# Host-side transposes of targets and projection weights, one expanded-probability buffer, and a re-cut TensorE loop with a reworked tail

A Trainium2 kernel in raw Bass, reviewed for correctness before it was run.

## The reference

~~~python
import numpy as np
import jax
import jax.numpy as jnp
def _softmax(x, axis=-1):
    return jax.nn.softmax(x, axis=axis)
def _gelu(x):
    return jax.nn.gelu(x, approximate=True)
def _silu(x):
    return jax.nn.silu(x)
def _sigmoid(x):
    return jax.nn.sigmoid(x)
def _layernorm(x, axis=-1, eps=1e-05):
    m = jnp.mean(x, axis=axis, keepdims=True)
    v = jnp.var(x, axis=axis, keepdims=True)
    return (x - m) / jnp.sqrt(v + eps)
def _scatter_add(tgt, idx, src, axis=0):
    return tgt.at[idx].add(src)
def _segment_sum(src, seg, n):
    return jax.ops.segment_sum(src, seg, n)
kernel_name = 'mk_rec_standalone_d1_rec_r8_dde62c'
def setup_inputs(seed: int=0):
    np.random.seed(seed)
    _w = jnp.asarray
    def _rec_inputs():
        import jax
        import jax.numpy as jnp
        _rk = jax.random.key(seed)
        r_target_item = -9.80646e-05 + 1.00041 * jax.random.normal(jax.random.fold_in(_rk, 1), (2048, 128), jnp.float32)
        r_history_sequence = -9.97791e-05 + 0.999858 * jax.random.normal(jax.random.fold_in(_rk, 2), (2048, 200, 128), jnp.float32)
        r_mask = jax.random.randint(jax.random.fold_in(_rk, 3), (2048, 200), 0, 2, jnp.int32)
        return (r_target_item, r_history_sequence, r_mask)
    r_target_item, r_history_sequence, r_mask = _rec_inputs()
    def _L0_rec_setup():
        import jax, jax.numpy as jnp
        import numpy as np
        B, S, D = (512, 200, 128)
        A, H = (128, 4)
        HD = A // H
        SCALE = HD ** 0.5
        NEG = -1000000000.0
        key = jax.random.key(seed)
        ks = jax.random.split(key, 7)
        return {'target_item': jax.random.normal(ks[0], (B, D), dtype=jnp.float32), 'history_sequence': jax.random.normal(ks[1], (B, S, D), dtype=jnp.float32), 'mask': jax.random.randint(ks[2], (B, S), 0, 2, dtype=jnp.int32), 'W_q': jax.random.normal(ks[3], (D, A), dtype=jnp.float32) / np.sqrt(D), 'W_k': jax.random.normal(ks[4], (D, A), dtype=jnp.float32) / np.sqrt(D), 'W_v': jax.random.normal(ks[5], (D, A), dtype=jnp.float32) / np.sqrt(D), 'W_o': jax.random.normal(ks[6], (A, D), dtype=jnp.float32) / np.sqrt(A)}
    _L0_rec_all = _L0_rec_setup()
    _L0_rec_in = {k: v for k, v in _L0_rec_all.items() if k in ('W_q', 'W_k', 'W_v', 'W_o')}
    del _L0_rec_all
    return {'r_target_item': r_target_item, 'r_history_sequence': r_history_sequence, 'r_mask': r_mask, 'L0_rec_W_q': _L0_rec_in['W_q'], 'L0_rec_W_k': _L0_rec_in['W_k'], 'L0_rec_W_v': _L0_rec_in['W_v'], 'L0_rec_W_o': _L0_rec_in['W_o']}
def reference(r_target_item, r_history_sequence, r_mask, L0_rec_W_q, L0_rec_W_k, L0_rec_W_v, L0_rec_W_o):
    import jax
    import jax.numpy as jnp
    def _L0_rec_ref(target_item, history_sequence, mask, W_q, W_k, W_v, W_o):
        import jax, jax.numpy as jnp
        import numpy as np
        B, S, D = (512, 200, 128)
        A, H = (128, 4)
        HD = A // H
        SCALE = HD ** 0.5
        NEG = -1000000000.0
        b = target_item.shape[0]
        q = (target_item @ W_q).reshape(b, H, HD)
        k = (history_sequence @ W_k).reshape(b, S, H, HD)
        v = (history_sequence @ W_v).reshape(b, S, H, HD)
        scores = jnp.einsum('bhd,bshd->bhs', q, k) / SCALE
        scores = jnp.where(mask[:, None, :] == 0, NEG, scores)
        attn = jax.nn.softmax(scores, axis=-1)
        out = jnp.einsum('bhs,bshd->bhd', attn, v).reshape(b, A)
        return out @ W_o
    y = _L0_rec_ref(r_target_item, r_history_sequence, r_mask, L0_rec_W_q, L0_rec_W_k, L0_rec_W_v, L0_rec_W_o)
    return y
_drawn_inputs = setup_inputs
def setup_inputs(seed=0):
    import zlib
    import numpy as np
    out = dict(_drawn_inputs(seed))
    spreads = {}
    factors = {}
    for name, (base, spread) in spreads.items():
        noise = np.random.default_rng([zlib.crc32(name.encode()), seed]).standard_normal(out[name].shape)
        drawn = base * np.exp(spread * noise) if base else spread * noise
        out[name] = jnp.asarray(drawn.astype(out[name].dtype))
    for name, factor in factors.items():
        out[name] = (out[name] * factor).astype(out[name].dtype)
    return out
~~~

## The kernel before

This version passed the check below.

~~~python
from contextlib import ExitStack
import concourse.bass as bass
from concourse import mybir
ALU = mybir.AluOpType
ACT = mybir.ActivationFunctionType
AX = mybir.AxisListType
F32 = mybir.dt.float32
I32 = mybir.dt.int32
def target_attention(nc, target, history, mask, w_q, w_k, w_v, w_o, out):
    B, S, D = history.shape
    P = 128
    H = 4
    HD = D // H
    Q = 32
    T = 25
    J = S // T
    A = 4
    B4 = 4
    GROUP = A * B4
    PAIR = 2 * GROUP
    NP = B // PAIR
    RING = 3
    SLOTS = 2 * RING
    ROUND = RING * PAIR
    NR = (NP + RING - 1) // RING
    BLOCKS = 3
    HALVES = ((0, 12), (12, T))
    TQ = 7
    BIG = 3e38
    INV_SCALE = float(HD) ** -0.5
    LOOPS = (NP - 1) // RING - 1
    IDLE_TURNS = 68
    assert D == P and GROUP * J == P and S == T * J and NP == RING * (LOOPS + 1) + 1
    history_v = history.rearrange("b (j t) d -> (b j) t d", t=T)
    with ExitStack() as ctx:
        def sb(name, shape, dt=F32):
            return ctx.enter_context(nc.sbuf_tensor(name, shape, dt))
        def ps(name, shape):
            return ctx.enter_context(nc.psum_tensor(name, shape, F32))
        def sem(name):
            return ctx.enter_context(nc.semaphore(name))
        hist = [sb(f"hist{n}", [P, T, D]) for n in range(SLOTS)]
        blocks = [sb(f"blocks{n}", [P, T, 4, Q]) for n in range(BLOCKS)]
        u_pad = [sb(f"u_pad{n}", [P, 2, B4, 4, Q]) for n in range(RING)]
        p_pad = [sb(f"p_pad{n}", [P, T, 2, Q]) for n in range(RING)]
        mask_sb = [sb(f"mask{n}", [P, S], I32) for n in range(RING)]
        neg_score = [sb(f"neg_score{n}", [P, S]) for n in range(2)]
        bias = [sb(f"bias{n}", [P, S]) for n in range(2)]
        neg_max = sb("neg_max", [P, 1])
        probs = [sb(f"probs{n}", [P, S]) for n in range(2)]
        probs_t = sb("probs_t", [P, TQ, Q])
        row_sum = [sb(f"row_sum{n}", [P, 1]) for n in range(2)]
        inv_sum = sb("inv_sum", [P, 1])
        weights = sb("weights", [P, TQ * Q])
        ctx_sb = sb("ctx_sb", [P, 2, D])
        ctx_t = sb("ctx_t", [P, H, ROUND])
        out_sb = sb("out_sb", [ROUND, D])
        x_sb = sb("x_sb", [ROUND, D])
        x_t = sb("x_t", [P, ROUND])
        u_sb = [sb(f"u_sb{n}", [P, H, ROUND]) for n in range(2)]
        w_in = sb("w_in", [P, 4, P])
        w_t = sb("w_t", [P, 3, P])
        w_qk = sb("w_qk", [P, H, P])
        w_vo = sb("w_vo", [P, H, P])
        ident = sb("ident", [P, P])
        own = sb("own", [P, 8])
        place_sel = sb("place_sel", [P, 4, 2, B4, J])
        par_sel = sb("par_sel", [P, 2, Q])
        ps_s = [ps(f"ps_s{n}", [P, 512]) for n in range(RING)]
        ps_c = [ps(f"ps_c{n}", [P, 512]) for n in range(2)]
        ps_p = ps("ps_p", [P, 512])
        ps_u = ps("ps_u", [P, 512])
        ps_y = ps("ps_y", [P, 512])
        qk_loaded = sem("qk_loaded")
        vo_loaded = sem("vo_loaded")
        x_loaded = sem("x_loaded")
        hist_loaded = [[sem(f"hist_loaded{n}_{h}") for h in range(2)] for n in range(SLOTS)]
        mask_loaded = [sem(f"mask_loaded{n}") for n in range(RING)]
        out_stored = sem("out_stored")
        ident_zero = sem("ident_zero")
        ident_ready = sem("ident_ready")
        u_pad_zero = sem("u_pad_zero")
        weights_zero = sem("weights_zero")
        inv_ready = sem("inv_ready")
        weighted = sem("weighted")
        own_ready = sem("own_ready")
        sel_ready = sem("sel_ready")
        w_t_done = sem("w_t_done")
        w_t_copied = sem("w_t_copied")
        w_v_t_done = sem("w_v_t_done")
        w_v_t_copied = sem("w_v_t_copied")
        w_qk_done = sem("w_qk_done")
        w_qk_copied = sem("w_qk_copied")
        w_vo_done = sem("w_vo_done")
        w_vo_copied = sem("w_vo_copied")
        x_t_done = sem("x_t_done")
        x_t_copied = sem("x_t_copied")
        u_done = sem("u_done")
        u_copied = sem("u_copied")
        u_pad_ready = sem("u_pad_ready")
        turned = sem("turned")
        scores_done = sem("scores_done")
        bias_ready = sem("bias_ready")
        max_ready = sem("max_ready")
        exp_done = sem("exp_done")
        probs_turned = sem("probs_turned")
        placed = sem("placed")
        expanded = sem("expanded")
        ctx_done = sem("ctx_done")
        ctx_copied = sem("ctx_copied")
        ctx_t_done = sem("ctx_t_done")
        ctx_t_copied = sem("ctx_t_copied")
        y_done = sem("y_done")
        y_copied = sem("y_copied")
        block = ctx.enter_context(nc.Block())
        def wait(eng, semaphore, count):
            if not isinstance(count, int) or count > 0:
                eng.wait_ge(semaphore, count)
        def rows_of(rnd):
            return min(ROUND, B - rnd * ROUND)
        @block.sync
        def _(sp):
            for n, w in enumerate((w_q, w_k)):
                sp.dma_start(w_in[:, n, :], w).then_inc(qk_loaded, 16)
            sp.dma_start(x_sb[:, :], target[0:ROUND, :]).then_inc(x_loaded, 16)
            def load_mask(p):
                wait(sp, bias_ready, p - RING + 1)
                rows = mask[p * Q:(p + 1) * Q, :]
                sp.dma_start(mask_sb[p % RING][:, :],
                             rows.unsqueeze(1).broadcast_to([Q, H, S])).then_inc(mask_loaded[p % RING], 16)
            for p in range(NP):
                for h, (t0, t1) in enumerate(HALVES):
                    for i in range(2):
                        g = 2 * p + i
                        wait(sp, ctx_done, 2 * (p - RING) + h + 1)
                        sp.dma_start(
                            hist[g % SLOTS][:, t0:t1, :], history_v[g * P:(g + 1) * P, t0:t1, :],
                        ).then_inc(hist_loaded[g % SLOTS][h], 16)
                    if i == 1 and h == 0 and p == 0:
                        load_mask(0)
                    if i == 1 and h == 0 and p + 1 < NP:
                        load_mask(p + 1)
                    if p == 0 and h == 0 and i == 1:
                        for n, w in ((2, w_v), (3, w_o)):
                            sp.dma_start(w_in[:, n, :], w).then_inc(vo_loaded, 16)
                if (p == 0 or p % RING == 2) and (p + 1) // RING + 1 < NR:
                    r = (p + 1) // RING + 1
                    sp.wait_ge(x_t_done, r)
                    sp.dma_start(x_sb[0:rows_of(r), :],
                                 target[r * ROUND:r * ROUND + rows_of(r), :]).then_inc(x_loaded, 16)
            sp.wait_ge(out_stored, 16 * NR)
        @block.gpsimd
        def _(pool):
            pool.memset(ident[:, :], 0.0).then_inc(ident_zero, 1)
            pool.wait_ge(ident_zero, 1)
            pool.affine_select(out=ident[:, :], in_=ident[:, :], compare_op=ALU.not_equal, fill=1.0,
                               base=0, pattern=[[-1, P]], channel_multiplier=1).then_inc(ident_ready, 1)
            for pad in u_pad:
                pool.memset(pad[:, :, :, :, :], 0.0).then_inc(u_pad_zero, 1)
            pool.memset(weights[:, :], 0.0).then_inc(weights_zero, 1)
            pool.wait_ge(ident_ready, 1)
            for l in range(2):
                pool.tensor_copy(place_sel[:, :, l], ident[:, :].rearrange("p (b x j) -> p x b j", b=B4, x=4),
                                 ).then_inc(sel_ready, 1)
            shares = ident[:, :].rearrange("p (i e r) -> p e i r", i=2, e=2)
            pool.tensor_tensor(par_sel[:, :, :], shares[:, 0], shares[:, 1], ALU.add).then_inc(sel_ready, 1)
            pool.wait_ge(u_pad_zero, RING)
            def spread(p):
                pool.wait_ge(u_copied, p // RING + 1)
                wait(pool, scores_done, 2 * (p - RING) + 2)
                at = (p % RING) * PAIR
                source = u_sb[(p // RING) % 2][:, :, at:at + PAIR].rearrange("p h (i a b) -> p a i b h", i=2, a=A)
                for k in range(4):
                    wait(pool, u_pad_ready, 16 * p + 4 * k)
                    for a in range(A):
                        c = (a + k) % 4
                        pad = u_pad[p % RING][Q * a:Q * a + Q, 0, 0, c, H * a:H * a + H]
                        to = bass.AP(pad.tensor, pad.offset,
                                     [list(pad.ap[0]), [16 * Q + 16, 2], [4 * Q, B4], [1, H]])
                        pool.tensor_copy(to, source[Q * c:Q * c + Q, a]).then_inc(u_pad_ready, 1)
            def mask_bias(p):
                pool.wait_ge(mask_loaded[p % RING], 16 * (p // RING + 1))
                pool.tensor_scalar(bias[p % 2][:, :], mask_sb[p % RING][:, :], 0.0, BIG,
                                   ALU.is_equal, ALU.mult).then_inc(bias_ready, 1)
            pool.wait_ge(sel_ready, 3)
            spread(0)
            spread(1)
            pool.wait_ge(u_pad_ready, 32)
            mask_bias(0)
            mask_bias(1)
            for p in range(NP):
                if p + 2 < NP:
                    pool.wait_ge(bias_ready, p + 2)
                    spread(p + 2)
                    pool.wait_ge(u_pad_ready, 16 * p + 48)
                    pool.wait_ge(max_ready, p + 1)
                    mask_bias(p + 2)
                if p % RING == 2 and p > RING:
                    r = p // RING - 1
                    pool.wait_ge(y_copied, r + 1)
                    pool.dma_start(out[r * ROUND:(r + 1) * ROUND, :], out_sb[:, :]).then_inc(out_stored, 16)
            for r in range(NR - 2, NR):
                pool.wait_ge(y_copied, r + 1)
                pool.dma_start(out[r * ROUND:r * ROUND + rows_of(r), :],
                               out_sb[0:rows_of(r), :]).then_inc(out_stored, 16)
        @block.tensor
        def _(pe):
            pe.wait_ge(ident_ready, 1)
            pe.wait_ge(qk_loaded, 32)
            for n in range(2):
                mm = pe.transpose(ps_p[:, n * P:(n + 1) * P], w_in[:, n, :], ident[:, :])
            mm.then_inc(w_t_done, 1)
            def transpose_target(r):
                wait(pe, u_copied, r)
                pe.wait_ge(x_loaded, 16 * (r + 1))
                pe.transpose(ps_u[:, 0:ROUND], x_sb[:, :], ident[0:ROUND, 0:ROUND]).then_inc(x_t_done, 1)
            def combine(r):
                pe.wait_ge(x_t_copied, r + 1)
                for h in range(H):
                    mm = pe.matmul(ps_u[:, h * ROUND:(h + 1) * ROUND], w_qk[:, h, :], x_t[:, :],
                                   start=True, stop=True)
                mm.then_inc(u_done, 1)
            def scores(p, ring, i):
                pe.wait_ge(turned, 4 * p + i + 3)
                if i == 0:
                    pe.wait_ge(u_pad_ready, 16 * p + 16)
                slot = (2 * ring + i) % BLOCKS
                for c in range(4):
                    for b in range(B4):
                        mm = pe.matmul(
                            ps_s[ring][Q * b:Q * b + Q, 0:S].rearrange("p (t j) -> p t j", j=J),
                            u_pad[ring][:, i, b, c, :],
                            blocks[slot][:, :, c, J * b:J * b + J],
                            start=(i == 0 and c == 0), stop=(i == 1 and c == 3),
                        )
                mm.then_inc(scores_done, 1)
            def place(q):
                pe.wait_ge(probs_turned, q + 1)
                wait(pe, expanded, q)
                for x in range(4):
                    for alpha in range(2):
                        mm = pe.matmul(
                            ps_p[64 * alpha:64 * alpha + 64, 0:4 * TQ * 16].rearrange(
                                "p (q x i r) -> p x q i r", q=TQ, x=4, i=2)[:, x],
                            place_sel[:, x].rearrange("p l b j -> p (l b j)"),
                            probs_t[:, :, :].rearrange("p q (i l r) -> p l q i r", i=2, l=2)[:, alpha],
                            start=True, stop=True,
                        )
                mm.then_inc(placed, 1)
            def context(ring, half):
                t0, t1 = HALVES[half]
                for t in range(t0, t1, 2):
                    for alpha in range(2):
                        rows = slice(64 * alpha, 64 * alpha + 64)
                        for i in range(2):
                            for par in range(min(2, t1 - t)):
                                at = Q * (2 * i + par)
                                mm = pe.matmul(
                                    ps_c[alpha][at:at + Q, 0:D],
                                    p_pad[ring][rows, t + par, i, :],
                                    hist[2 * ring + i][rows, t + par, :],
                                    start=(t == 0), stop=(t + par + 2 >= T),
                                )
                mm.then_inc(ctx_done, 1)
            def turn_context():
                for alpha in range(2):
                    mm = pe.matmul(ps_y[:, 64 * alpha:64 * alpha + 64], ctx_sb[:, alpha, :],
                                   par_sel[:, :, :].rearrange("p i r -> p (i r)"), start=True, stop=True)
                mm.then_inc(ctx_t_done, 1)
            def outputs(q):
                pe.wait_ge(ctx_t_copied, q)
                for h in range(H):
                    mm = pe.matmul(ps_u[0:ROUND, H * ROUND:H * ROUND + D], ctx_t[:, h, :], w_vo[:, h, :],
                                   start=(h == 0), stop=(h == H - 1))
                mm.then_inc(y_done, 1)
            def step(q, ring, r, first=False, ahead=True, targets=True):
                place(q)
                if not first:
                    pe.wait_ge(ctx_copied, 2 * q)
                    turn_context()
                if targets and (ring == 2 or first):
                    transpose_target(r + 2 if ring == 2 else 1)
                if targets and ring == 0 and not first:
                    combine(r + 1)
                if ring == 1 and not (isinstance(r, int) and r == 0):
                    outputs(q - 1)
                if ahead:
                    scores(q + 1, (ring + 1) % RING, 0)
                    pe.wait_ge(expanded, q + 1)
                    scores(q + 1, (ring + 1) % RING, 1)
                else:
                    pe.wait_ge(expanded, q + 1)
                context(ring, 0)
                context(ring, 1)
                if first:
                    combine(1)
            transpose_target(0)
            pe.wait_ge(w_t_copied, 1)
            of_head = (ps_s[0], ps_s[1], ps_s[2], ps_c[0])
            for h in range(H):
                rows = slice(h * HD, (h + 1) * HD)
                pe.matmul(of_head[h][:, 0:P], w_t[rows, 0, :], w_t[rows, 1, :],
                          start=True, stop=True).then_inc(w_qk_done, 1)
            pe.wait_ge(w_qk_copied, 4)
            combine(0)
            pe.wait_ge(sel_ready, 3)
            pe.wait_ge(vo_loaded, 32)
            pe.transpose(ps_p[:, 2 * P:3 * P], w_in[:, 2, :], ident[:, :]).then_inc(w_v_t_done, 1)
            pe.wait_ge(w_v_t_copied, 1)
            for h in range(H):
                rows = slice(h * HD, (h + 1) * HD)
                pe.matmul(of_head[h][:, P:2 * P], w_t[rows, 2, :], w_in[rows, 3, :],
                          start=True, stop=True).then_inc(w_vo_done, 1)
            pe.wait_ge(w_vo_copied, 4)
            for _ in range(IDLE_TURNS):
                pe.transpose(ps_p[:, 0:P], ident[:, :], ident[:, :])
            for i in range(2):
                scores(0, 0, i)
            step(0, 0, 0, first=True)
            step(1, 1, 0)
            with pe.Fori(0, LOOPS) as r:
                step(3 * r + 2, 2, r)
                step(3 * r + 3, 0, r + 1)
                step(3 * r + 4, 1, r + 1)
            step(NP - 2, 2, NR - 2, targets=False)
            step(NP - 1, 0, NR - 1, ahead=False, targets=False)
            outputs(NP - 1)
            pe.wait_ge(ctx_copied, 2 * NP)
            turn_context()
            outputs(NP)
        @block.scalar
        def _(act):
            act.wait_ge(w_t_done, 1)
            act.copy(w_t[:, 0:2, :], ps_p[:, 0:2 * P].rearrange("p (n c) -> p n c", n=2)).then_inc(w_t_copied, 1)
            def copy_target(r):
                act.wait_ge(x_t_done, r + 1)
                wait(act, u_done, r)
                act.copy(x_t[:, :], ps_u[:, 0:ROUND]).then_inc(x_t_copied, 1)
            def copy_combined(r):
                act.wait_ge(u_done, r + 1)
                wait(act, u_pad_ready, 16 * RING * (r - 1))
                act.copy(u_sb[r % 2][:, :, :], ps_u[:, 0:H * ROUND].rearrange("p (h n) -> p h n", h=H)).then_inc(u_copied, 1)
            def exponent(p):
                act.wait_ge(max_ready, p + 1)
                wait(act, weighted, p - 1)
                act.activation(probs[p % 2][:, :], neg_score[p % 2][:, :], ACT.Exp, bias=neg_max[:, 0:1],
                               scale=-1.0, accum_out=row_sum[p % 2][:, 0:1]).then_inc(exp_done, 1)
            def expand(p):
                act.wait_ge(placed, p + 1)
                act.wait_ge(own_ready, 1)
                wait(act, ctx_done, 2 * (p - RING) + 2)
                source = ps_p[:, 0:T * 16].rearrange("p (n l h) -> p l n h", l=2, h=H)
                for k in range(8):
                    op = act.activation(
                        p_pad[p % RING][:, :, :, H * k:H * k + H].rearrange("p t i h -> p (t i) h"),
                        source[:, k // 4], ACT.Copy, scale=own[:, k:k + 1])
                op.then_inc(expanded, 1)
            def finish(p):
                act.wait_ge(ctx_done, 2 * p + 2)
                wait(act, ctx_t_done, p)
                for alpha in range(2):
                    act.copy(ctx_sb[:, alpha, :], ps_c[alpha][:, 0:D]).then_inc(ctx_copied, 1)
            def copy_context(p):
                act.wait_ge(ctx_t_done, p + 1)
                wait(act, y_done, p // RING)
                at = (p % RING) * PAIR
                act.copy(
                    ctx_t[:, :, at:at + PAIR].rearrange("p h (i l n) -> p i l n h", i=2, l=2),
                    ps_y[:, 0:P].rearrange("p (l i n h) -> p i l n h", l=2, i=2, h=H),
                ).then_inc(ctx_t_copied, 1)
            def store(r):
                act.wait_ge(y_done, r + 1)
                wait(act, out_stored, 16 * r)
                act.copy(out_sb[:, :], ps_u[0:ROUND, H * ROUND:H * ROUND + D]).then_inc(y_copied, 1)
            copy_target(0)
            of_head = (ps_s[0], ps_s[1], ps_s[2], ps_c[0])
            for h in range(H):
                act.wait_ge(w_qk_done, h + 1)
                act.mul(w_qk[:, h, :], of_head[h][:, 0:P], -INV_SCALE).then_inc(w_qk_copied, 1)
            copy_combined(0)
            act.wait_ge(w_v_t_done, 1)
            act.copy(w_t[:, 2, :], ps_p[:, 2 * P:3 * P]).then_inc(w_v_t_copied, 1)
            for h in range(H):
                act.wait_ge(w_vo_done, h + 1)
                act.copy(w_vo[:, h, :], of_head[h][:, P:2 * P]).then_inc(w_vo_copied, 1)
            for q in range(NP):
                exponent(q)
                if q >= 1:
                    finish(q - 1)
                expand(q)
                if q >= 1:
                    copy_context(q - 1)
                r = q // RING
                if (q == 0 or q % RING == 2) and (q + 1) // RING + 1 < NR:
                    copy_target((q + 1) // RING + 1)
                if q % RING == 0 and r + 1 < NR:
                    copy_combined(r + 1)
                if q % RING == 1 and r >= 1:
                    store(r - 1)
            finish(NP - 1)
            store(NR - 2)
            copy_context(NP - 1)
            store(NR - 1)
        @block.vector
        def _(dve):
            dve.wait_ge(ident_ready, 1)
            dve.tensor_reduce(own[:, :], ident[:, :].rearrange("p (l k j) -> p k l j", l=2, k=8),
                              AX.XY, ALU.add).then_inc(own_ready, 1)
            def turn(p, i, half):
                g = 2 * p + i
                t0, t1 = HALVES[half]
                dve.wait_ge(hist_loaded[g % SLOTS][half], 16 * (g // SLOTS + 1))
                wait(dve, scores_done, g - BLOCKS + 1)
                dve.transpose(
                    blocks[g % BLOCKS][:, t0:t1].rearrange("p t c k -> p (t c k)"),
                    hist[g % SLOTS][:, t0:t1, :].rearrange("p t d -> p (t d)"),
                ).then_inc(turned, 1)
            def maximum(p):
                dve.wait_ge(scores_done, 2 * p + 2)
                dve.wait_ge(bias_ready, p + 1)
                wait(dve, exp_done, p)
                dve.tensor_tensor_reduce(out=neg_score[p % 2][:, :], in0=ps_s[p % RING][:, 0:S],
                                         in1=bias[p % 2][:, :], scale=1.0, scalar=BIG, op0=ALU.add, op1=ALU.min,
                                         accum_out=neg_max[:, 0:1]).then_inc(max_ready, 1)
            def turn_probs(p):
                dve.wait_ge(exp_done, p + 1)
                if p == 0:
                    dve.wait_ge(weights_zero, 1)
                wait(dve, probs_turned, p)
                dve.reciprocal(inv_sum[:, :], row_sum[p % 2][:, :]).then_inc(inv_ready, 1)
                dve.wait_ge(inv_ready, p + 1)
                dve.tensor_scalar(weights[:, 0:S], probs[p % 2][:, :], inv_sum[:, 0:1], None,
                                  ALU.mult).then_inc(weighted, 1)
                dve.wait_ge(weighted, p + 1)
                wait(dve, placed, p)
                dve.transpose(probs_t[:, :, :].rearrange("p q r -> p (q r)"), weights[:, :]).then_inc(probs_turned, 1)
            for p in range(NP + 1):
                if p < NP:
                    turn(p, 0, 0)
                if p >= 1:
                    maximum(p - 1)
                if p < NP:
                    turn(p, 1, 0)
                if p >= 1:
                    turn_probs(p - 1)
                if p < NP:
                    turn(p, 0, 1)
                    turn(p, 1, 1)
_INS = ["r_target_item", "r_history_sequence", "r_mask",
        "L0_rec_W_q", "L0_rec_W_k", "L0_rec_W_v", "L0_rec_W_o"]
def kernel(**inputs):
    import numpy as np
    import concourse.bacc as bacc
    from concourse.bass_utils import run_bass_kernel_spmd
    nc = bacc.Bacc("TRN2", target_bir_lowering=False, num_devices=1)
    arrays, args = {}, []
    for name in _INS:
        a = np.asarray(inputs[name])
        if name == "r_mask":
            a = a.reshape(-1, 2, 4, 4, 8, 25).transpose(0, 3, 1, 2, 5, 4).reshape(-1, 200)
        a = np.ascontiguousarray(a)
        arrays[name] = a
        args.append(nc.dram_tensor(name, a.shape, mybir.dt.from_np(a.dtype), kind="ExternalInput").ap())
    out = nc.dram_tensor("out", arrays["r_target_item"].shape, F32, kind="ExternalOutput").ap()
    target_attention(nc, *args, out)
    return run_bass_kernel_spmd(nc, [arrays], core_ids=[0]).results[0]["out"]
~~~

## The change

The host now transposes the targets and W_q, W_k and W_v, so their TensorE transposes and PSUM copies disappear, and all targets stay resident in `x_t`. The expanded probabilities use one buffer instead of three. Step 1 moves into the dynamic loop, which then runs uniform triples of steps; a zeroed `ctx_t` lets the first trip's output projection run on defined data, and its result is discarded. The tail interleaves the output projection of the second-to-last round with the last context matmuls and keeps TensorE warm while it waits.

~~~diff
--- before.py
+++ after.py
@@ -5,9 +5,9 @@
 ACT = mybir.ActivationFunctionType
 AX = mybir.AxisListType
 F32 = mybir.dt.float32
 I32 = mybir.dt.int32
-def target_attention(nc, target, history, mask, w_q, w_k, w_v, w_o, out):
+def target_attention(nc, target_t, history, mask, w_q_t, w_k_t, w_v_t, w_o, out):
     B, S, D = history.shape
     P = 128
     H = 4
     HD = D // H
@@ -28,9 +28,10 @@
     TQ = 7
     BIG = 3e38
     INV_SCALE = float(HD) ** -0.5
     LOOPS = (NP - 1) // RING - 1
-    IDLE_TURNS = 68
+    IDLE = 10
+    WARM = 12
     assert D == P and GROUP * J == P and S == T * J and NP == RING * (LOOPS + 1) + 1
     history_v = history.rearrange("b (j t) d -> (b j) t d", t=T)
     with ExitStack() as ctx:
         def sb(name, shape, dt=F32):
@@ -41,9 +42,9 @@
             return ctx.enter_context(nc.semaphore(name))
         hist = [sb(f"hist{n}", [P, T, D]) for n in range(SLOTS)]
         blocks = [sb(f"blocks{n}", [P, T, 4, Q]) for n in range(BLOCKS)]
         u_pad = [sb(f"u_pad{n}", [P, 2, B4, 4, Q]) for n in range(RING)]
-        p_pad = [sb(f"p_pad{n}", [P, T, 2, Q]) for n in range(RING)]
+        p_pad = sb("p_pad", [P, T, 2, Q])
         mask_sb = [sb(f"mask{n}", [P, S], I32) for n in range(RING)]
         neg_score = [sb(f"neg_score{n}", [P, S]) for n in range(2)]
         bias = [sb(f"bias{n}", [P, S]) for n in range(2)]
         neg_max = sb("neg_max", [P, 1])
@@ -54,13 +55,11 @@
         weights = sb("weights", [P, TQ * Q])
         ctx_sb = sb("ctx_sb", [P, 2, D])
         ctx_t = sb("ctx_t", [P, H, ROUND])
         out_sb = sb("out_sb", [ROUND, D])
-        x_sb = sb("x_sb", [ROUND, D])
-        x_t = sb("x_t", [P, ROUND])
+        x_t = sb("x_t", [P, NR * ROUND])
         u_sb = [sb(f"u_sb{n}", [P, H, ROUND]) for n in range(2)]
         w_in = sb("w_in", [P, 4, P])
-        w_t = sb("w_t", [P, 3, P])
         w_qk = sb("w_qk", [P, H, P])
         w_vo = sb("w_vo", [P, H, P])
         ident = sb("ident", [P, P])
         own = sb("own", [P, 8])
@@ -73,8 +72,10 @@
         ps_y = ps("ps_y", [P, 512])
         qk_loaded = sem("qk_loaded")
         vo_loaded = sem("vo_loaded")
         x_loaded = sem("x_loaded")
+        rest_loaded = sem("rest_loaded")
+        x_zero = sem("x_zero")
         hist_loaded = [[sem(f"hist_loaded{n}_{h}") for h in range(2)] for n in range(SLOTS)]
         mask_loaded = [sem(f"mask_loaded{n}") for n in range(RING)]
         out_stored = sem("out_stored")
         ident_zero = sem("ident_zero")
@@ -84,18 +85,12 @@
         inv_ready = sem("inv_ready")
         weighted = sem("weighted")
         own_ready = sem("own_ready")
         sel_ready = sem("sel_ready")
-        w_t_done = sem("w_t_done")
-        w_t_copied = sem("w_t_copied")
-        w_v_t_done = sem("w_v_t_done")
-        w_v_t_copied = sem("w_v_t_copied")
         w_qk_done = sem("w_qk_done")
         w_qk_copied = sem("w_qk_copied")
         w_vo_done = sem("w_vo_done")
         w_vo_copied = sem("w_vo_copied")
-        x_t_done = sem("x_t_done")
-        x_t_copied = sem("x_t_copied")
         u_done = sem("u_done")
         u_copied = sem("u_copied")
         u_pad_ready = sem("u_pad_ready")
         turned = sem("turned")
@@ -119,11 +114,9 @@
         def rows_of(rnd):
             return min(ROUND, B - rnd * ROUND)
         @block.sync
         def _(sp):
-            for n, w in enumerate((w_q, w_k)):
-                sp.dma_start(w_in[:, n, :], w).then_inc(qk_loaded, 16)
-            sp.dma_start(x_sb[:, :], target[0:ROUND, :]).then_inc(x_loaded, 16)
+            sp.dma_start(w_in[:, 0, :], w_q_t).then_inc(qk_loaded, 16)
             def load_mask(p):
                 wait(sp, bias_ready, p - RING + 1)
                 rows = mask[p * Q:(p + 1) * Q, :]
                 sp.dma_start(mask_sb[p % RING][:, :],
@@ -139,16 +132,10 @@
                     if i == 1 and h == 0 and p == 0:
                         load_mask(0)
                     if i == 1 and h == 0 and p + 1 < NP:
                         load_mask(p + 1)
-                    if p == 0 and h == 0 and i == 1:
-                        for n, w in ((2, w_v), (3, w_o)):
-                            sp.dma_start(w_in[:, n, :], w).then_inc(vo_loaded, 16)
-                if (p == 0 or p % RING == 2) and (p + 1) // RING + 1 < NR:
-                    r = (p + 1) // RING + 1
-                    sp.wait_ge(x_t_done, r)
-                    sp.dma_start(x_sb[0:rows_of(r), :],
-                                 target[r * ROUND:r * ROUND + rows_of(r), :]).then_inc(x_loaded, 16)
+                if p == 1:
+                    sp.dma_start(x_t[:, ROUND:B], target_t[:, ROUND:B]).then_inc(rest_loaded, 16)
             sp.wait_ge(out_stored, 16 * NR)
         @block.gpsimd
         def _(pool):
             pool.memset(ident[:, :], 0.0).then_inc(ident_zero, 1)
@@ -157,8 +144,10 @@
                                base=0, pattern=[[-1, P]], channel_multiplier=1).then_inc(ident_ready, 1)
             for pad in u_pad:
                 pool.memset(pad[:, :, :, :, :], 0.0).then_inc(u_pad_zero, 1)
             pool.memset(weights[:, :], 0.0).then_inc(weights_zero, 1)
+            pool.memset(ctx_t[:, :, :], 0.0).then_inc(ctx_t_copied, 1)
+            pool.memset(x_t[:, B:NR * ROUND], 0.0).then_inc(x_zero, 1)
             pool.wait_ge(ident_ready, 1)
             for l in range(2):
                 pool.tensor_copy(place_sel[:, :, l], ident[:, :].rearrange("p (b x j) -> p x b j", b=B4, x=4),
                                  ).then_inc(sel_ready, 1)
@@ -183,11 +172,13 @@
                 pool.tensor_scalar(bias[p % 2][:, :], mask_sb[p % RING][:, :], 0.0, BIG,
                                    ALU.is_equal, ALU.mult).then_inc(bias_ready, 1)
             pool.wait_ge(sel_ready, 3)
             spread(0)
+            pool.wait_ge(u_pad_ready, 16)
+            mask_bias(0)
+            pool.wait_ge(bias_ready, 1)
             spread(1)
             pool.wait_ge(u_pad_ready, 32)
-            mask_bias(0)
             mask_bias(1)
             for p in range(NP):
                 if p + 2 < NP:
                     pool.wait_ge(bias_ready, p + 2)
@@ -204,21 +195,14 @@
                 pool.dma_start(out[r * ROUND:r * ROUND + rows_of(r), :],
                                out_sb[0:rows_of(r), :]).then_inc(out_stored, 16)
         @block.tensor
         def _(pe):
-            pe.wait_ge(ident_ready, 1)
-            pe.wait_ge(qk_loaded, 32)
-            for n in range(2):
-                mm = pe.transpose(ps_p[:, n * P:(n + 1) * P], w_in[:, n, :], ident[:, :])
-            mm.then_inc(w_t_done, 1)
-            def transpose_target(r):
+            def combine(r):
                 wait(pe, u_copied, r)
-                pe.wait_ge(x_loaded, 16 * (r + 1))
-                pe.transpose(ps_u[:, 0:ROUND], x_sb[:, :], ident[0:ROUND, 0:ROUND]).then_inc(x_t_done, 1)
-            def combine(r):
-                pe.wait_ge(x_t_copied, r + 1)
+                at = r * ROUND
                 for h in range(H):
-                    mm = pe.matmul(ps_u[:, h * ROUND:(h + 1) * ROUND], w_qk[:, h, :], x_t[:, :],
+                    mm = pe.matmul(ps_u[:, h * ROUND:(h + 1) * ROUND], w_qk[:, h, :],
+                                   x_t[:, bass.ds(at, ROUND)] if not isinstance(r, int) else x_t[:, at:at + ROUND],
                                    start=True, stop=True)
                 mm.then_inc(u_done, 1)
             def scores(p, ring, i):
                 pe.wait_ge(turned, 4 * p + i + 3)
@@ -256,9 +240,9 @@
                             for par in range(min(2, t1 - t)):
                                 at = Q * (2 * i + par)
                                 mm = pe.matmul(
                                     ps_c[alpha][at:at + Q, 0:D],
-                                    p_pad[ring][rows, t + par, i, :],
+                                    p_pad[rows, t + par, i, :],
                                     hist[2 * ring + i][rows, t + par, :],
                                     start=(t == 0), stop=(t + par + 2 >= T),
                                 )
                 mm.then_inc(ctx_done, 1)
@@ -267,76 +251,76 @@
                     mm = pe.matmul(ps_y[:, 64 * alpha:64 * alpha + 64], ctx_sb[:, alpha, :],
                                    par_sel[:, :, :].rearrange("p i r -> p (i r)"), start=True, stop=True)
                 mm.then_inc(ctx_t_done, 1)
             def outputs(q):
-                pe.wait_ge(ctx_t_copied, q)
+                pe.wait_ge(ctx_t_copied, q + 1)
                 for h in range(H):
                     mm = pe.matmul(ps_u[0:ROUND, H * ROUND:H * ROUND + D], ctx_t[:, h, :], w_vo[:, h, :],
                                    start=(h == 0), stop=(h == H - 1))
                 mm.then_inc(y_done, 1)
-            def step(q, ring, r, first=False, ahead=True, targets=True):
+            def step(q, ring, r, first=False):
                 place(q)
                 if not first:
                     pe.wait_ge(ctx_copied, 2 * q)
                     turn_context()
-                if targets and (ring == 2 or first):
-                    transpose_target(r + 2 if ring == 2 else 1)
-                if targets and ring == 0 and not first:
-                    combine(r + 1)
-                if ring == 1 and not (isinstance(r, int) and r == 0):
-                    outputs(q - 1)
-                if ahead:
-                    scores(q + 1, (ring + 1) % RING, 0)
-                    pe.wait_ge(expanded, q + 1)
-                    scores(q + 1, (ring + 1) % RING, 1)
-                else:
-                    pe.wait_ge(expanded, q + 1)
+                    if ring == 0:
+                        combine(r + 1)
+                    if ring == 1:
+                        outputs(q - 1)
+                scores(q + 1, (ring + 1) % RING, 0)
+                pe.wait_ge(expanded, q + 1)
+                scores(q + 1, (ring + 1) % RING, 1)
                 context(ring, 0)
                 context(ring, 1)
                 if first:
+                    pe.wait_ge(rest_loaded, 16)
+                    pe.wait_ge(x_zero, 1)
                     combine(1)
-            transpose_target(0)
-            pe.wait_ge(w_t_copied, 1)
             of_head = (ps_s[0], ps_s[1], ps_s[2], ps_c[0])
+            pe.wait_ge(qk_loaded, 32)
             for h in range(H):
                 rows = slice(h * HD, (h + 1) * HD)
-                pe.matmul(of_head[h][:, 0:P], w_t[rows, 0, :], w_t[rows, 1, :],
+                pe.matmul(of_head[h][:, 0:P], w_in[rows, 0, :], w_in[rows, 1, :],
                           start=True, stop=True).then_inc(w_qk_done, 1)
             pe.wait_ge(w_qk_copied, 4)
+            pe.wait_ge(x_loaded, 16)
             combine(0)
-            pe.wait_ge(sel_ready, 3)
             pe.wait_ge(vo_loaded, 32)
-            pe.transpose(ps_p[:, 2 * P:3 * P], w_in[:, 2, :], ident[:, :]).then_inc(w_v_t_done, 1)
-            pe.wait_ge(w_v_t_copied, 1)
             for h in range(H):
                 rows = slice(h * HD, (h + 1) * HD)
-                pe.matmul(of_head[h][:, P:2 * P], w_t[rows, 2, :], w_in[rows, 3, :],
+                pe.matmul(of_head[h][:, P:2 * P], w_in[rows, 2, :], w_in[rows, 3, :],
                           start=True, stop=True).then_inc(w_vo_done, 1)
             pe.wait_ge(w_vo_copied, 4)
-            for _ in range(IDLE_TURNS):
-                pe.transpose(ps_p[:, 0:P], ident[:, :], ident[:, :])
-            for i in range(2):
-                scores(0, 0, i)
+            pe.wait_ge(sel_ready, 3)
+            for _ in range(IDLE):
+                pe.matmul(ps_p[:, 0:Q], ident[:, :], ident[:, 0:Q], start=True, stop=True)
+            scores(0, 0, 0)
+            scores(0, 0, 1)
             step(0, 0, 0, first=True)
-            step(1, 1, 0)
             with pe.Fori(0, LOOPS) as r:
+                step(3 * r + 1, 1, r)
                 step(3 * r + 2, 2, r)
                 step(3 * r + 3, 0, r + 1)
-                step(3 * r + 4, 1, r + 1)
-            step(NP - 2, 2, NR - 2, targets=False)
-            step(NP - 1, 0, NR - 1, ahead=False, targets=False)
+            step(NP - 3, 1, NR - 2)
+            step(NP - 2, 2, NR - 2)
+            place(NP - 1)
+            pe.wait_ge(ctx_copied, 2 * (NP - 1))
+            turn_context()
+            for _ in range(WARM):
+                pe.transpose(ps_s[1][:, 0:P], ident[:, :], ident[:, :])
+            pe.wait_ge(expanded, NP)
+            context(0, 0)
             outputs(NP - 1)
+            context(0, 1)
             pe.wait_ge(ctx_copied, 2 * NP)
             turn_context()
             outputs(NP)
         @block.scalar
         def _(act):
-            act.wait_ge(w_t_done, 1)
-            act.copy(w_t[:, 0:2, :], ps_p[:, 0:2 * P].rearrange("p (n c) -> p n c", n=2)).then_inc(w_t_copied, 1)
-            def copy_target(r):
-                act.wait_ge(x_t_done, r + 1)
-                wait(act, u_done, r)
-                act.copy(x_t[:, :], ps_u[:, 0:ROUND]).then_inc(x_t_copied, 1)
+            act.dma_start(w_in[:, 1, :], w_k_t).then_inc(qk_loaded, 16)
+            act.dma_start(x_t[:, 0:ROUND], target_t[:, 0:ROUND]).then_inc(x_loaded, 16)
+            for n, w in ((2, w_v_t), (3, w_o)):
+                act.dma_start(w_in[:, n, :], w).then_inc(vo_loaded, 16)
             def copy_combined(r):
                 act.wait_ge(u_done, r + 1)
                 wait(act, u_pad_ready, 16 * RING * (r - 1))
                 act.copy(u_sb[r % 2][:, :, :], ps_u[:, 0:H * ROUND].rearrange("p (h n) -> p h n", h=H)).then_inc(u_copied, 1)
@@ -347,13 +331,13 @@
                                scale=-1.0, accum_out=row_sum[p % 2][:, 0:1]).then_inc(exp_done, 1)
             def expand(p):
                 act.wait_ge(placed, p + 1)
                 act.wait_ge(own_ready, 1)
-                wait(act, ctx_done, 2 * (p - RING) + 2)
+                wait(act, ctx_done, 2 * p)
                 source = ps_p[:, 0:T * 16].rearrange("p (n l h) -> p l n h", l=2, h=H)
                 for k in range(8):
                     op = act.activation(
-                        p_pad[p % RING][:, :, :, H * k:H * k + H].rearrange("p t i h -> p (t i) h"),
+                        p_pad[:, :, :, H * k:H * k + H].rearrange("p t i h -> p (t i) h"),
                         source[:, k // 4], ACT.Copy, scale=own[:, k:k + 1])
                 op.then_inc(expanded, 1)
             def finish(p):
                 act.wait_ge(ctx_done, 2 * p + 2)
@@ -361,26 +345,23 @@
                 for alpha in range(2):
                     act.copy(ctx_sb[:, alpha, :], ps_c[alpha][:, 0:D]).then_inc(ctx_copied, 1)
             def copy_context(p):
                 act.wait_ge(ctx_t_done, p + 1)
-                wait(act, y_done, p // RING)
+                wait(act, y_done, p // RING + 1 if p >= RING else 0)
                 at = (p % RING) * PAIR
                 act.copy(
                     ctx_t[:, :, at:at + PAIR].rearrange("p h (i l n) -> p i l n h", i=2, l=2),
                     ps_y[:, 0:P].rearrange("p (l i n h) -> p i l n h", l=2, i=2, h=H),
                 ).then_inc(ctx_t_copied, 1)
             def store(r):
-                act.wait_ge(y_done, r + 1)
+                act.wait_ge(y_done, r + 2)
                 wait(act, out_stored, 16 * r)
                 act.copy(out_sb[:, :], ps_u[0:ROUND, H * ROUND:H * ROUND + D]).then_inc(y_copied, 1)
-            copy_target(0)
             of_head = (ps_s[0], ps_s[1], ps_s[2], ps_c[0])
             for h in range(H):
                 act.wait_ge(w_qk_done, h + 1)
                 act.mul(w_qk[:, h, :], of_head[h][:, 0:P], -INV_SCALE).then_inc(w_qk_copied, 1)
             copy_combined(0)
-            act.wait_ge(w_v_t_done, 1)
-            act.copy(w_t[:, 2, :], ps_p[:, 2 * P:3 * P]).then_inc(w_v_t_copied, 1)
             for h in range(H):
                 act.wait_ge(w_vo_done, h + 1)
                 act.copy(w_vo[:, h, :], of_head[h][:, P:2 * P]).then_inc(w_vo_copied, 1)
             for q in range(NP):
@@ -390,16 +371,14 @@
                 expand(q)
                 if q >= 1:
                     copy_context(q - 1)
                 r = q // RING
-                if (q == 0 or q % RING == 2) and (q + 1) // RING + 1 < NR:
-                    copy_target((q + 1) // RING + 1)
                 if q % RING == 0 and r + 1 < NR:
                     copy_combined(r + 1)
                 if q % RING == 1 and r >= 1:
                     store(r - 1)
+            store(NR - 2)
             finish(NP - 1)
-            store(NR - 2)
             copy_context(NP - 1)
             store(NR - 1)
         @block.vector
         def _(dve):
@@ -457,10 +436,12 @@
     for name in _INS:
         a = np.asarray(inputs[name])
         if name == "r_mask":
             a = a.reshape(-1, 2, 4, 4, 8, 25).transpose(0, 3, 1, 2, 5, 4).reshape(-1, 200)
+        if name in ("r_target_item", "L0_rec_W_q", "L0_rec_W_k", "L0_rec_W_v"):
+            a = a.T
         a = np.ascontiguousarray(a)
         arrays[name] = a
         args.append(nc.dram_tensor(name, a.shape, mybir.dt.from_np(a.dtype), kind="ExternalInput").ap())
-    out = nc.dram_tensor("out", arrays["r_target_item"].shape, F32, kind="ExternalOutput").ap()
+    out = nc.dram_tensor("out", arrays["r_target_item"].shape[::-1], F32, kind="ExternalOutput").ap()
     target_attention(nc, *args, out)
     return run_bass_kernel_spmd(nc, [arrays], core_ids=[0]).results[0]["out"]
~~~

## The check

The check is the build for the chip, then a run in the instruction-level simulator with its race detector on. The run must end, and the outputs must be finite and agree with the reference within bounds. The ways it can end:

A. it passes
B. a data race: two accesses to the same memory (SBUF, PSUM or DRAM) that nothing orders, a PSUM bank conflict among them
C. a semaphore race: a wait that different increments can meet, or an increment or clear that is not ordered with a wait and can change what the wait sees
D. deadlock or hang: instructions wait on each other for ever, whether the build finds the cycle, the simulator stops, or the run times out
E. NaN or inf turns up in an output or on the way
F. wrong values: finite, but they differ from the reference by more than the check allows
G. a read of memory that was never written or still holds another tile's data, or an access out of bounds
H. the build refuses the kernel: no space, an operand or instruction that the hardware rules do not allow, or a check of the builder such as low-precision accumulation
I. the chip stops the program with an error

## The review, before the run

Constants: NP=64, NR=22, ROUND=96, LOOPS=20. The loop covers steps 1 to 60; 61, 62 and the open-coded 63 follow.

**Checked and found safe**
- Weights: `w_in[:, 0..2]` hold W_q.T, W_k.T and W_v.T, as `w_t` did. `qk_loaded` gets 16 from SP and 16 from ACT, and the wait is for 32, so both are needed. `vo_loaded` likewise needs both its DMAs.
- `x_t`: three disjoint writers (0:96, 96:2048, 2048:2112). `combine(0)` waits `x_loaded`; `combine(1)` waits `rest_loaded` and `x_zero`, and later calls follow in PE order. The last dynamic call is `combine(21)`, columns 2016:2112, in bounds.
- `out` takes the reversed shape, (2048, 128).
- `p_pad`: `wait(act, ctx_done, 2 * p)` makes expand(p) follow both halves of context(p-1). The PE waits `expanded` before context(p). There is no cycle.
- `ident`: PE's `sel_ready >= 3` implies `ident_ready`, because Pool waits for that first.
- `ps_s[1]` warm-up: the last reader is maximum(61). `place(63)` waits on turn_probs(63), later on the same VectorE queue.
- `ps_u`: copy_combined(1) precedes exponent(1) on ACT, and place(1) depends on that, so the step 1 projection cannot overlap that copy.
- `y_done`: step 1 gives 1 (discarded), step 4 gives 2, step 61 gives 21, and the tail gives 22 and 23. `store(r)` waits r+2, so store(20) needs 22 and store(21) needs 23.
- Tail order: store(20) precedes finish(63), and the PE waits `ctx_copied` 128 before `outputs(64)` overwrites `ps_u`. No deadlock.
- Pool start: mask_bias(0) needs only the first mask DMA; spread(1) follows without a cycle.
- SBUF: two `p_pad` copies freed (12.8 KB per partition) against 8.4 KB for `x_t`.

**Least trusted: `ctx_t` on the first trip**

Step 1 used to skip its projection. Now `step(3 * r + 1, 1, r)` with r=0 runs `outputs(0)`, which waits `ctx_t_copied >= 1`. Pool's memset alone supplies that count, through `pool.memset(ctx_t[:, :, :], 0.0).then_inc(ctx_t_copied, 1)`. The four matmuls then read all 96 columns, `ctx_t[:, h, :]`.

On ACT, iteration q=1 runs exponent(1), finish(0), expand(1), then `copy_context(0)`, which writes `ctx_t[:, :, 0:32]`. Its waits are `ctx_t_done >= 1` and `wait(act, y_done, p // RING + 1 if p >= RING else 0)`. For p=0 the second count is 0, and the helper emits nothing.

`ctx_t_done` becomes 1 at `turn_context()`, immediately before `outputs(0)` on PE. The earlier ACT waits in that iteration (`max_ready` 2, `ctx_done` 2, `placed` 2) also name events before `outputs(0)`. So ACT's write and PE's read share columns 0:32 with no order either way.

The wait needed was `y_done >= 1`. It would not deadlock, since `outputs(0)` needs only the memset. For p=1 and p=2, finish(p) first waits for a context issued after `outputs(0)`, so those are ordered. From p=3 the `y_done` wait protects them: copy_context(3) needs 2, which is `outputs(3)`.

The result of `outputs(0)` is never stored, so the values stay right. In time, expand(1) runs eight activations first, so the PE probably reads before ACT writes. Neither fact is an ordering, and a happens-before detector should report the pair.

A related weakness is that `ctx_t_copied` is raised by both Pool and ACT, and `copy_context(0)` never waits for the memset directly. Pool's queue order followed by `bias_ready` gives an indirect chain, so ambiguity over the semaphore is the less likely report.

Numerics are unchanged. The dynamic slice `bass.ds(at, ROUND)` on a matmul operand is a small build risk.

Chances: A 12%, B 73%, C 7%, D 2%, E 1%, F 2%, G 1%, H 2%, I 0%.

Forecast: B

## The result

The version failed with a data race.

~~~text
RaceCondition: Single-core race (core 0)
WRITE(ctx_t) without proper synchronization with prior op READ(ctx_t) which is PE instruction #209, but this WRITE is only synchronized with PE instructions through #208.
Prior Instruction I-2708 :  PE Matmult wait:S[ctx_t_copied]>=R[PE_tmp_2691] out=[dt.float32@ps_u_set+384:[[512, 96], [1, 128]]] in=[dt.float32@w_vo_set:[[512, 128], [1, 128]], dt.float32@ctx_t_set:[[384, 128], [1, 96]]] start_tensor_calc=True stop_tensor_calc=False tile_size=(128, 128) tile_position=(0, 0) 
Current Instruction I-3696 : ACT TensorCopy wait:S[ctx_t_done]>=1 out=[dt.float32@ctx_t_set:[[384, 128], [1, 32], [96, 4]]] in=[dt.float32@ps_y_set:[[512, 128], [32, 2], [64, 2], [1, 32]]]  update:S[ctx_t_copied]++1
~~~

## The repair

A later version passed the same check. Against the failing version:

~~~diff
--- before.py
+++ after.py
@@ -29,7 +29,7 @@
     BIG = 3e38
     INV_SCALE = float(HD) ** -0.5
     LOOPS = (NP - 1) // RING - 1
-    IDLE = 10
+    IDLE = 51
     WARM = 12
     assert D == P and GROUP * J == P and S == T * J and NP == RING * (LOOPS + 1) + 1
     history_v = history.rearrange("b (j t) d -> (b j) t d", t=T)
@@ -292,7 +292,7 @@
             pe.wait_ge(w_vo_copied, 4)
             pe.wait_ge(sel_ready, 3)
             for _ in range(IDLE):
-                pe.matmul(ps_p[:, 0:Q], ident[:, :], ident[:, 0:Q], start=True, stop=True)
+                pe.matmul(ps_p[0:Q, 0:Q], ident[:, 0:Q], ident[:, 0:Q], start=True, stop=True)
             scores(0, 0, 0)
             scores(0, 0, 1)
             step(0, 0, 0, first=True)
@@ -346,7 +346,7 @@
                     act.copy(ctx_sb[:, alpha, :], ps_c[alpha][:, 0:D]).then_inc(ctx_copied, 1)
             def copy_context(p):
                 act.wait_ge(ctx_t_done, p + 1)
-                wait(act, y_done, p // RING + 1 if p >= RING else 0)
+                act.wait_ge(y_done, p // RING + 1)
                 at = (p % RING) * PAIR
                 act.copy(
                     ctx_t[:, :, at:at + PAIR].rearrange("p h (i l n) -> p i l n h", i=2, l=2),
~~~

## Which parts matter

Each of these was run through the same check:

- only the part of the repair at lines 32 to 32 (from `IDLE = 10`) of the failing version: failed with a data race, as before
- only the part of the repair at lines 295 to 295 (from `pe.matmul(ps_p[:, 0:Q], ident[:, :], ident[:, 0:Q], start=True, stop=T`) of the failing version: failed with a data race, as before
- only the part of the repair at lines 349 to 349 (from `wait(act, y_done, p // RING + 1 if p >= RING else 0)`) of the failing version: passed the check

## Why

The change gives step 1 an output projection that it did not have before. The old code skipped it with `if ring == 1 and not (isinstance(r, int) and r == 0):`. The new first loop trip runs `step(3 * r + 1, 1, r)` with r=0, so PE runs `outputs(0)`. That call waits for `pe.wait_ge(ctx_t_copied, q + 1)`, a count of 1 that Pool's memset supplies. It then reads all 96 columns of `ctx_t[:, h, :]`.

The next writer of `ctx_t` is `copy_context(0)` on ScalarE. Its guard was moved up by one projection only for later rounds: `wait(act, y_done, p // RING + 1 if p >= RING else 0)`. For p=0 the count is 0, and the helper emits nothing because of `count > 0`. What remains is `act.wait_ge(ctx_t_done, p + 1)`. The tool prints just that: `wait:S[ctx_t_done]>=1`, on a write of 32 columns by 4 heads.

PE's program order fits the numbers in the message if one matmul counts as one instruction and nothing else (waits, register and loop instructions) is counted:

- w_qk 4, `combine(0)` 4, w_vo 4 and idle 10 end at #22.
- The two `scores` calls for pair 0 end at #54.
- Step 0 adds `place` 8, two `scores` 32, context 48 + 52, and `combine(1)` 4. It ends at #198.
- Step 1 of the first trip adds `place` 8 and `turn_context` 2, ending at #208.

So #208 is the matmul that raises `ctx_t_done` to 1, and #209 is the first matmul of `outputs(0)`. ScalarE is ordered after #208 only. PE may still be reading columns 0:32 when ScalarE writes them.

The cure is the line `act.wait_ge(y_done, p // RING + 1)`. For p=0 it waits for `y_done` 1, which the last matmul of `outputs(0)` raises. The tensor engine page says matmuls complete in program order, so that increment covers all four reads. No cycle arises: the wait in `outputs(0)` is met by the memset, and the ScalarE work that PE waits for before it comes ahead of `copy_context(0)` in ScalarE's order. For p of 3 and above the count is the same as before. This orders the two accesses and does not merely silence the check. Applied alone, it passed.

The other two changed places, `IDLE = 51` and the smaller idle matmul into `ps_p[0:Q, 0:Q]`, alter only filler work before the first scores. Each alone failed with the same kind of race, so they have nothing to do with the fault.

The new wait also applies to p=1 and p=2. By the code these were already ordered: `finish(p)` waits for a context that PE issues after `outputs(0)`. A repair that adds the wait for p=0 only should therefore suffice, but that was not run. The runs do not show what output values the failing version would have produced, nor what the longer idle stretch gains in time.

## On a chip

By the code the race should not change the result: `outputs(0)` writes values into `ps_u` that no `store` copies, since `store(0)` waits for `y_done` 2, and `outputs(3)` starts afresh there with `start=(h == 0)`. The Trainium skill's architecture overview calls unsynchronised access to the same memory a real hazard, but here the result of the racing read is discarded, so the objection is in effect the checker's. No chip run is shown.

## The review in hindsight

The review was right about the letter, the buffer and the pair of instructions. The deciding step was to evaluate the guard for p=0: "For p=0 the second count is 0, and the helper emits nothing." It then placed the remaining event on PE: "`ctx_t_done` becomes 1 at `turn_context()`, immediately before `outputs(0)` on PE." The tool's #208 and #209 are exactly that boundary.

It also refused to let likely timing stand in for an order, although ScalarE runs eight activations first. The wait it proposed, `y_done >= 1`, is what the repair adds.

Its side worry about `ctx_t_copied` being raised by both Pool and ScalarE did not come about: the check passed with the `y_done` line alone changed, and both increments remain. The review had rated that the less likely report.

## What to carry to other kernels

When a dummy first trip is added to make a loop uniform, its reads are real accesses even if the result is thrown away. Every later writer of those buffers on another engine must be ordered after the dummy read, by its own wait or by one that its engine has already passed. When increments shift by one, evaluate each guard at its smallest indices, especially through a helper that drops waits with a count of 0. A semaphore raised just before a read does not order a write after that read.
